# A change to a kernel

A Trainium2 kernel in raw Bass. Each change is traced through the code before it is run; then its result is given, and at the end why.

## The inputs

From the reference program:

~~~python
kernel_name = 'mk_adj_seq_d2_adj_r2_7f30c1'
~~~

The reference program's inputs, by name, type and shape:

~~~text
x: float32 [32, 256, 256]
adj: int32 [32, 256, 256]
L0_gnn_Wq: float32 [256, 256]
L0_gnn_Wk: float32 [256, 256]
L0_gnn_Wv: float32 [256, 256]
L0_gnn_Wo: float32 [256, 256]
L0_gnn_bo: float32 [256]
L0_gnn_gamma: float32 [256]
L0_gnn_beta: float32 [256]
L1_gnn_W: float32 [512, 256]
L1_gnn_b: float32 [256]
L1_gnn_gamma: float32 [256]
L1_gnn_beta: float32 [256]
~~~

## The kernel

This version passes the check below.

~~~python
from contextlib import ExitStack
import concourse.bass as bass
from concourse import mybir
F32 = mybir.dt.float32
F32R = mybir.dt.float32r
BF16 = mybir.dt.bfloat16
I32 = mybir.dt.int32
ALU = mybir.AluOpType
ACT = mybir.ActivationFunctionType
P = 128
MASKED = -(2.0 ** 100)
LN_EPS = 1e-5
DEGREE_EPS = 1e-13
def gnn_kernel(nc: bass.Bass, x, adj, Wq, Wk, Wv, Wo, bo, gamma0, beta0, W1, b1, gamma1, beta1, out):
    G, N, D = x.shape
    T = N // P
    C = D // P
    J = 2
    SCALE = float(D) ** -0.5
    ROOT = float(D) ** -0.5
    assert T == 2 and C == 2 and N == D == 256 and W1.shape[0] == J * D
    FIRST, LAST = -1, G + 2
    LOOP_FIRST = 5
    LOOP_PAIRS = (G - 3 - LOOP_FIRST) // 2
    LOOP_END = LOOP_FIRST + 2 * LOOP_PAIRS
    with ExitStack() as ctx:
        def sb(name, shape, dt=F32):
            return ctx.enter_context(nc.sbuf_tensor(name, shape, dt))
        def sem(name):
            return ctx.enter_context(nc.semaphore(name))
        def split_pair(name, shape):
            return sb(name + "_hi", shape, F32R), sb(name + "_lo", shape, F32R)
        ident = sb("ident", [P, P])
        ident_b = sb("ident_b", [P, P], BF16)
        ones_b = sb("ones_b", [P, 1], BF16)
        minus_half, eps_c = (sb(n, [P, 2 * T]) for n in ("minus_half", "eps_c"))
        wq_s, wk_s, wv_s, wo_s = (sb(n, [P, C, D]) for n in ("wq_s", "wk_s", "wv_s", "wo_s"))
        wqT, wkT, wvT = (sb(n, [P, C, D]) for n in ("wqT", "wkT", "wvT"))
        w1_s = sb("w1_s", [P, J * C, D])
        wqk_hi, wqk_lo = split_pair("wqk", [P, C, D])
        wvo_hi, wvo_lo = split_pair("wvo", [P, C, D])
        w1_hi, w1_lo = split_pair("w1", [P, J * C, D])
        bo_r, gamma0_r, beta0_r, gamma1_r, beta1_r = (
            sb(n, [P, T, D]) for n in ("bo_r", "gamma0_r", "beta0_r", "gamma1_r", "beta1_r"))
        b1_r = sb("b1_r", [P, D])
        x_s = sb("x_s", [P, 2, T, D])
        adj_s = sb("adj_s", [P, 2, T, N], I32)
        kind = sb("kind", [P, T, N], BF16)
        no_edge = sb("no_edge", [P, 2, T, N], BF16)
        maskT = sb("maskT", [P, 2, T, J, N], F32R)
        x_bo = sb("x_bo", [P, 2, T, D])
        xT_hi, xT_lo = split_pair("xT", [P, C, N])
        qT_hi, qT_lo = split_pair("qT", [P, C, N])
        v_hi, v_lo = split_pair("v", [P, T, D])
        neg_score = sb("neg_score", [P, T, N])
        neg_max = sb("neg_max", [P, T])
        prob = sb("prob", [P, T, N])
        prob_sum = sb("prob_sum", [P, 2, T])
        inv_sum = sb("inv_sum", [P, T])
        pT_hi, pT_lo = split_pair("pT", [P, T, N])
        y0 = sb("y0", [P, T, D])
        h = sb("h", [P, 2, T, D])
        h_hi, h_lo = split_pair("h", [P, T, D])
        nb_hi, nb_lo = split_pair("nb", [P, C, J * N])
        degree = sb("degree", [P, T * J])
        inv_degree = sb("inv_degree", [P, 2, T * J])
        z_a = sb("z_a", [P, T, D])
        z_b = sb("z_b", [P, T, D])
        y1 = sb("y1", [P, 2, T, D])
        square = sb("square", [P, 2 * T, D])
        ln_sum = sb("ln_sum", [P, 2, 2 * T])
        neg_mean = sb("neg_mean", [P, 2, 2 * T])
        scaled_mean = sb("scaled_mean", [P, 2, 2 * T])
        var = sb("var", [P, 2, 2 * T])
        var_eps = sb("var_eps", [P, 2 * T])
        rstd = sb("rstd", [P, 2, 2 * T])
        shift = sb("shift", [P, 2, 2 * T])
        bank = [ctx.enter_context(nc.psum_tensor(f"bank{i}", [P, 512], F32)) for i in range(8)]
        BQ, BV, BS, BZ0, BZ1, BN0, BN1, BO0 = bank
        q_ps = pT_ps = BQ
        v_ps = xT_ps = BV
        s_ps = BS
        deg_ps = BS[:, 0:T * J]
        z_ps = [BZ0, BZ1]
        o_ps = [BO0, BZ0]
        kindT_ps = BO0[:, :].bitcast(BF16)[:, 0:T * N]
        nb_ps = [BN0, BN1]
        qk_in, vo_in, w1_in, vectors_in = (sem(n) for n in ("qk_in", "vo_in", "w1_in", "vectors_in"))
        x_in = [sem("x_in0"), sem("x_in1")]
        adj_in = [sem("adj_in0"), sem("adj_in1")]
        stored = [sem("stored0"), sem("stored1")]
        zeros_set, ident_set, const_set = sem("zeros_set"), sem("ident_set"), sem("const_set")
        wT_made, wT_out, w_made, w_hi_set, w_ready = (
            sem(n) for n in ("wT_made", "wT_out", "w_made", "w_hi_set", "w_ready"))
        xT_made, kindT_made, q_made, v_made, s_made, z_made, pT_made, o_made, nb_made, deg_made = (
            sem(n) for n in ("xT_made", "kindT_made", "q_made", "v_made", "s_made", "z_made",
                             "pT_made", "o_made", "nb_made", "deg_made"))
        q_hi_set, v_hi_set, xT_hi_set, pT_hi_set, nb_hi_set, h_hi_set = (
            sem(n) for n in ("q_hi_set", "v_hi_set", "xT_hi_set", "pT_hi_set", "nb_hi_set", "h_hi_set"))
        prob_set = sem("prob_set")
        squares_set = [sem("squares0_set"), sem("squares1_set")]
        norm_set = [sem("norm0_set"), sem("norm1_set")]
        kind_set, no_edge_set, masks_set, q_lo_set, v_lo_set, xT_lo_set, pT_lo_set, nb_lo_set = (
            sem(n) for n in ("kind_set", "no_edge_set", "masks_set", "q_lo_set", "v_lo_set",
                             "xT_lo_set", "pT_lo_set", "nb_lo_set"))
        mean_set = [sem("mean0_set"), sem("mean1_set")]
        neg_mean_set = [sem("neg_mean0_set"), sem("neg_mean1_set")]
        scored, inv_sum_set, degree_set, inv_degree_set, z_a_set, z_b_set, y0_set, y1_set = (
            sem(n) for n in ("scored", "inv_sum_set", "degree_set", "inv_degree_set", "z_a_set",
                             "z_b_set", "y0_set", "y1_set"))
        x_bo_set, scaled0, h_set, h_lo_set, scaled1, out_set = (
            sem(n) for n in ("x_bo_set", "scaled0", "h_set", "h_lo_set", "scaled1", "out_set"))
        var_set = [sem("var0_set"), sem("var1_set")]
        rstd_set = [sem("rstd0_set"), sem("rstd1_set")]
        shift_set = [sem("shift0_set"), sem("shift1_set")]
        def there(c):
            return 0 <= c < G
        def wait(eng, s, value):
            if not isinstance(value, int) or value > 0:
                eng.wait_ge(s, value)
        def steps(eng, step):
            for c in range(FIRST, LOOP_FIRST):
                step(0, c)
            with eng.Fori(0, LOOP_PAIRS) as pair:
                for b in range(2):
                    step(2 * pair, LOOP_FIRST + b)
            for c in range(LOOP_END, LAST + 1):
                step(0, c)
        def dma_count(p, c):
            return 8 * p + 16 * (c // 2 + 1)
        VECTORS_IN = 16 * (5 * T + 1)
        block = ctx.enter_context(nc.Block())
        @block.sync
        def _(sp):
            def load(p, c):
                sp.dma_start(x_s[:, c % 2, :, :], x[p + c].rearrange("(t p) d -> p t d", p=P))\
                  .then_inc(x_in[c % 2], 16)
            def load_adj(p, c):
                sp.dma_start(adj_s[:, c % 2, :, :], adj[p + c].rearrange("(t p) m -> p t m", p=P))\
                  .then_inc(adj_in[c % 2], 16)
            for w, s in ((Wq, wq_s), (Wk, wk_s)):
                sp.dma_start(s[:, :, :], w.rearrange("(c p) e -> p c e", p=P)).then_inc(qk_in, 16)
            load(0, 0)
            load_adj(0, 0)
            load(0, 1)
            load_adj(0, 1)
            def step(p, c):
                if there(c + 3):
                    wait(sp, xT_made, p + c + 2)
                    wait(sp, x_bo_set, p + c + 2)
                    load(p, c + 3)
                    wait(sp, kind_set, p + c + 2)
                    load_adj(p, c + 3)
                if there(c - 3):
                    wait(sp, out_set, p + c - 2)
                    sp.dma_start(out[p + c - 3].rearrange("(t p) d -> p t d", p=P),
                                 y1[:, (c - 3) % 2, :, :]).then_inc(stored[(c - 3) % 2], 16)
            steps(sp, step)
            for s in stored:
                sp.wait_ge(s, 16 * (G // 2))
        @block.tensor
        def _(pe):
            def product(dst, lhs, rhs, first, last):
                (a_hi, a_lo), (b_hi, b_lo) = lhs, rhs
                pe.matmul(dst, a_lo, b_hi, start=first, stop=False)
                pe.matmul(dst, a_hi, b_lo, start=False, stop=False)
                return pe.matmul(dst, a_hi, b_hi, start=False, stop=last)
            pe.wait_ge(ident_set, 1)
            for n, (w, ps) in enumerate(((wq_s, BQ), (wk_s, BV), (wv_s, BS))):
                pe.wait_ge(qk_in if n < 2 else vo_in, 32)
                for k in range(C):
                    for e in range(C):
                        mm = pe.transpose(ps[:, e * D + k * P:e * D + (k + 1) * P],
                                          w[:, k, e * P:(e + 1) * P], ident[:, :])
                mm.then_inc(wT_made, 1)
            for n, (lhs, rhs, ps) in enumerate(((wqT, wkT, BZ0), (wvT, wo_s, BZ1))):
                pe.wait_ge(wT_out, 2 + n)
                for k in range(C):
                    for e in range(C):
                        mm = pe.matmul(ps[:, k * D:(k + 1) * D], lhs[:, e, k * P:(k + 1) * P],
                                       rhs[:, e, :], start=(e == 0), stop=(e == C - 1))
                mm.then_inc(w_made, 1)
            def z_tile(p, c, t):
                for j in range(J):
                    for d in range(C):
                        cols = slice(j * N + t * P, j * N + (t + 1) * P)
                        mm = product(z_ps[t][:, j * D:(j + 1) * D],
                                     (nb_hi[:, d, cols], nb_lo[:, d, cols]),
                                     (w1_hi[:, j * C + d, :], w1_lo[:, j * C + d, :]),
                                     d == 0, d == C - 1)
                mm.then_inc(z_made, 1)
            def nb_chunk(p, c, d):
                wait(pe, nb_lo_set, C * (p + c - 1) + d + 1)
                for n, part in enumerate((h_lo, h_hi)):
                    for m in range(T):
                        mm = pe.matmul(nb_ps[d][:, :], part[:, m, d * P:(d + 1) * P],
                                       maskT[:, c % 2, m, :, :].rearrange("p j n -> p (j n)"),
                                       start=(n == 0 and m == 0), stop=(n == 1 and m == T - 1))
                mm.then_inc(nb_made, 1)
            def step(p, c):
                if there(c):
                    if c == 0:
                        pe.wait_ge(w_ready, 3)
                    wait(pe, xT_lo_set, p + c + 1)
                    for d in range(C):
                        for k in range(C):
                            cols = slice(d * P, (d + 1) * P)
                            mm = product(q_ps[:, d * N:(d + 1) * N],
                                         (wqk_hi[:, k, cols], wqk_lo[:, k, cols]),
                                         (xT_hi[:, k, :], xT_lo[:, k, :]), k == 0, k == C - 1)
                    mm.then_inc(q_made, 1)
                if there(c - 2):
                    nb_chunk(p, c - 2, 1)
                if there(c):
                    for t in range(T):
                        for k in range(C):
                            rows = slice(t * P, (t + 1) * P)
                            mm = product(v_ps[:, t * D:(t + 1) * D],
                                         (xT_hi[:, k, rows], xT_lo[:, k, rows]),
                                         (wvo_hi[:, k, :], wvo_lo[:, k, :]), k == 0, k == C - 1)
                    mm.then_inc(v_made, 1)
                    wait(pe, q_lo_set, p + c + 1)
                    wait(pe, degree_set, p + c - 1)
                    for t in range(T):
                        for d in range(C):
                            rows = slice(t * P, (t + 1) * P)
                            mm = product(s_ps[:, t * N:(t + 1) * N],
                                         (qT_hi[:, d, rows], qT_lo[:, d, rows]),
                                         (xT_hi[:, d, :], xT_lo[:, d, :]), d == 0, d == C - 1)
                    mm.then_inc(s_made, 1)
                if there(c - 2):
                    wait(pe, nb_lo_set, C * (p + c - 1))
                    wait(pe, y0_set, T * min(c, G) if isinstance(p, int) else T * (p + c))
                    z_tile(p, c, 0)
                if there(c - 1):
                    wait(pe, masks_set, p + c)
                    wait(pe, scored, T * min(c + 1, G) if isinstance(p, int) else T * (p + c + 1))
                    for t in range(T):
                        for j in range(J):
                            for m in range(T):
                                mask_b = maskT[:, (c - 1) % 2, m, j, :].bitcast(BF16)[
                                    :, 2 * t * P + 1:2 * (t + 1) * P:2]
                                mm = pe.matmul(deg_ps[:, t * J + j:t * J + j + 1], mask_b, ones_b[:, :],
                                               start=(m == 0), stop=(m == T - 1))
                    mm.then_inc(deg_made, 1)
                if there(c):
                    wait(pe, prob_set, T * (p + c + 1))
                    for t in range(T):
                        for m in range(T):
                            mm = pe.transpose(pT_ps[:, m * N + t * P:m * N + (t + 1) * P],
                                              prob[:, t, m * P:(m + 1) * P], ident[:, :])
                    mm.then_inc(pT_made, 1)
                if there(c + 1):
                    wait(pe, x_in[(c + 1) % 2], dma_count(p, c + 1))
                    wait(pe, v_lo_set, p + c + 1)
                    if c == -1:
                        pe.wait_ge(wT_out, 3)
                    for t in range(T):
                        for k in range(C):
                            mm = pe.transpose(xT_ps[:, k * N + t * P:k * N + (t + 1) * P],
                                              x_s[:, (c + 1) % 2, t, k * P:(k + 1) * P], ident[:, :])
                    mm.then_inc(xT_made, 1)
                if there(c - 2):
                    wait(pe, z_b_set, T * (p + c - 2))
                    z_tile(p, c, 1)
                if there(c):
                    wait(pe, pT_lo_set, p + c + 1)
                    wait(pe, v_lo_set, p + c + 1)
                    wait(pe, masks_set, p + c + 1)
                    for t in range(T):
                        if t == 1:
                            wait(pe, z_b_set, T * (p + c - 2) + 1)
                            wait(pe, y0_set, T * (p + c))
                        for m in range(T):
                            rows = slice(t * P, (t + 1) * P)
                            mm = product(o_ps[t][:, 0:D], (pT_hi[:, m, rows], pT_lo[:, m, rows]),
                                         (v_hi[:, m, :], v_lo[:, m, :]), m == 0, m == T - 1)
                        mm.then_inc(o_made, 1)
                if there(c - 1):
                    wait(pe, h_hi_set, p + c)
                    wait(pe, h_lo_set, p + c)
                    nb_chunk(p, c - 1, 0)
                if there(c + 1):
                    wait(pe, kind_set, p + c + 2)
                    if c == -1:
                        pe.wait_ge(ident_set, 2)
                    wait(pe, y0_set, T * (p + c) + 1)
                    for t in range(T):
                        for m in range(T):
                            mm = pe.transpose(kindT_ps[:, m * N + t * P:m * N + (t + 1) * P],
                                              kind[:, t, m * P:(m + 1) * P], ident_b[:, :])
                    mm.then_inc(kindT_made, 1)
            steps(pe, step)
        @block.scalar
        def _(act):
            for w, s in ((Wv, wv_s), (Wo, wo_s)):
                act.dma_start(s[:, :, :], w.rearrange("(c p) e -> p c e", p=P)).then_inc(vo_in, 16)
            act.dma_start(w1_s[:, :, :], W1.rearrange("(c p) e -> p c e", p=P)).then_inc(w1_in, 16)
            for v, s in ((bo, bo_r), (gamma0, gamma0_r), (beta0, beta0_r), (gamma1, gamma1_r), (beta1, beta1_r)):
                for t in range(T):
                    act.dma_start(s[:, t, :], v.partition_broadcast(P)).then_inc(vectors_in, 16)
            act.dma_start(b1_r[:, :], b1.partition_broadcast(P)).then_inc(vectors_in, 16)
            act.wait_ge(w1_in, 16)
            act.activation(w1_hi[:, :, :], w1_s[:, :, :], ACT.Copy).then_inc(w_hi_set, 1)
            for n, (hi, ps) in enumerate(((wqk_hi, BZ0), (wvo_hi, BZ1))):
                act.wait_ge(w_made, n + 1)
                act.activation(hi[:, :, :].rearrange("p c n -> p (c n)"), ps[:, :], ACT.Copy)\
                   .then_inc(w_hi_set, 1)
            def flat(a):
                return a[:, :, :].rearrange("p c n -> p (c n)")
            def norm(layer, p, g, t):
                y = y0[:, t, :] if layer == 0 else y1[:, g % 2, t, :]
                col = T * layer + t
                wait(act, shift_set[layer], p + g + 1)
                act.activation(y, y, ACT.Identity, bias=shift[:, g % 2, col:col + 1],
                               scale=rstd[:, g % 2, col:col + 1]).then_inc(norm_set[layer], 1)
            def squares(layer, p, g):
                y = y0[:, :, :] if layer == 0 else y1[:, g % 2, :, :]
                wait(act, mean_set[layer], p + g + 1)
                for t in range(T):
                    col = T * layer + t
                    act.activation(square[:, col, :], y[:, t, :], ACT.Square, scale=ROOT,
                                   bias=scaled_mean[:, g % 2, col:col + 1],
                                   accum_out=var[:, g % 2, col:col + 1]).then_inc(squares_set[layer], 1)
            def step(p, c):
                if there(c - 1):
                    squares(0, p, c - 1)
                if there(c - 2):
                    wait(act, nb_made, C * (p + c - 2) + 1)
                    act.activation(nb_hi[:, 0, :], nb_ps[0][:, :], ACT.Copy).then_inc(nb_hi_set, 1)
                if there(c):
                    wait(act, q_made, p + c + 1)
                    act.activation(flat(qT_hi), q_ps[:, :], ACT.Copy).then_inc(q_hi_set, 1)
                if there(c - 2):
                    wait(act, nb_made, C * (p + c - 1))
                    act.activation(nb_hi[:, 1, :], nb_ps[1][:, :], ACT.Copy).then_inc(nb_hi_set, 1)
                if there(c - 1):
                    norm(0, p, c - 1, 0)
                if there(c):
                    wait(act, v_made, p + c + 1)
                    act.activation(flat(v_hi), v_ps[:, :], ACT.Copy).then_inc(v_hi_set, 1)
                if there(c - 1):
                    norm(0, p, c - 1, 1)
                if there(c - 3):
                    squares(1, p, c - 3)
                if there(c):
                    for t in range(T):
                        wait(act, scored, T * (p + c) + t + 1)
                        act.activation(prob[:, t, :], neg_score[:, t, :], ACT.Exp, scale=-1.0,
                                       bias=neg_max[:, t:t + 1],
                                       accum_out=prob_sum[:, c % 2, t:t + 1]).then_inc(prob_set, 1)
                    wait(act, pT_made, p + c + 1)
                    act.activation(flat(pT_hi), pT_ps[:, :], ACT.Copy).then_inc(pT_hi_set, 1)
                if there(c - 1):
                    wait(act, h_set, p + c)
                    wait(act, nb_made, C * (p + c - 1))
                    act.activation(flat(h_hi), h[:, (c - 1) % 2, :, :].rearrange("p t d -> p (t d)"),
                                   ACT.Copy).then_inc(h_hi_set, 1)
                if there(c + 1):
                    wait(act, xT_made, p + c + 2)
                    act.activation(flat(xT_hi), xT_ps[:, :], ACT.Copy).then_inc(xT_hi_set, 1)
                if there(c - 3):
                    for t in range(T):
                        norm(1, p, c - 3, t)
            steps(act, step)
        @block.vector
        def _(dve):
            def flat(a):
                return a[:, :, :].rearrange("p c n -> p (c n)")
            def low(lo, full, hi):
                return dve.tensor_tensor(lo, full, hi.bitcast(F32), ALU.subtract)
            for n, (wT, ps) in enumerate(((wqT, BQ), (wkT, BV), (wvT, BS))):
                dve.wait_ge(wT_made, n + 1)
                dve.tensor_copy(flat(wT), ps[:, :]).then_inc(wT_out, 1)
            dve.wait_ge(w_hi_set, 1)
            low(flat(w1_lo), flat(w1_s), flat(w1_hi)).then_inc(w_ready, 1)
            for n, (lo, hi, ps) in enumerate(((wqk_lo, wqk_hi, BZ0), (wvo_lo, wvo_hi, BZ1))):
                dve.wait_ge(w_hi_set, n + 2)
                low(flat(lo), ps[:, :], flat(hi)).then_inc(w_ready, 1)
            dve.wait_ge(vectors_in, VECTORS_IN)
            def mask(p, c, j):
                ins = dve.tensor_scalar(maskT[:, c % 2, :, j, :],
                                        kindT_ps.rearrange("p (m n) -> p m n", m=T),
                                        float(j + 1), None, ALU.is_equal)
                if j == J - 1:
                    ins.then_inc(masks_set, 1)
            def edge_kind(p, c):
                wait(dve, adj_in[c % 2], dma_count(p, c))
                wait(dve, kindT_made, p + c)
                wait(dve, no_edge_set, p + c)
                dve.tensor_scalar(kind[:, :, :], adj_s[:, c % 2, :, :], -1.0, 3.0, ALU.max, ALU.min)\
                   .then_inc(kind_set, 1)
            def edge_mask(p, c):
                wait(dve, kind_set, p + c + 1)
                dve.tensor_scalar(no_edge[:, c % 2, :, :], kind[:, :, :], 0.0, MASKED,
                                  ALU.is_equal, ALU.mult).then_inc(no_edge_set, 1)
            def z_first(p, c, t):
                wait(dve, z_made, T * (p + c) + t + 1)
                wait(dve, inv_degree_set, p + c + 1)
                dve.scalar_tensor_tensor(out=z_a[:, t, :], in0=z_ps[t][:, 0:D],
                                         scalar=inv_degree[:, c % 2, t * J:t * J + 1], in1=b1_r[:, :],
                                         op0=ALU.mult, op1=ALU.add).then_inc(z_a_set, 1)
            def z_second(p, c, t):
                wait(dve, z_a_set, T * (p + c) + t + 1)
                dve.scalar_tensor_tensor(out=z_b[:, t, :], in0=z_ps[t][:, D:2 * D],
                                         scalar=inv_degree[:, c % 2, t * J + 1:t * J + 2],
                                         in1=z_a[:, t, :], op0=ALU.mult, op1=ALU.add).then_inc(z_b_set, 1)
            def relu_residual(p, c, t):
                wait(dve, z_b_set, T * (p + c) + t + 1)
                wait(dve, stored[c % 2], dma_count(p, c - 2))
                dve.scalar_tensor_tensor(out=y1[:, c % 2, t, :], in0=z_b[:, t, :], scalar=0.0,
                                         in1=h[:, c % 2, t, :], op0=ALU.max, op1=ALU.add,
                                         accum_out=ln_sum[:, c % 2, T + t:T + t + 1]).then_inc(y1_set, 1)
            def attention_residual(p, c, t):
                wait(dve, o_made, T * (p + c) + t + 1)
                wait(dve, inv_sum_set, p + c + 1)
                wait(dve, x_bo_set, p + c + 1)
                wait(dve, h_set, p + c)
                dve.scalar_tensor_tensor(out=y0[:, t, :], in0=o_ps[t][:, 0:D], scalar=inv_sum[:, t:t + 1],
                                         in1=x_bo[:, c % 2, t, :], op0=ALU.mult, op1=ALU.add,
                                         accum_out=ln_sum[:, c % 2, t:t + 1]).then_inc(y0_set, 1)
            def means(layer, p, g):
                s = slice(T * layer, T * (layer + 1))
                wait(dve, (y0_set, y1_set)[layer], T * (p + g + 1))
                wait(dve, shift_set[layer], p + g - 1)
                dve.tensor_scalar(scaled_mean[:, g % 2, s], ln_sum[:, g % 2, s], -ROOT / D, None, ALU.mult)\
                   .then_inc(mean_set[layer], 1)
                dve.tensor_scalar(neg_mean[:, g % 2, s], ln_sum[:, g % 2, s], -1.0 / D, None, ALU.mult)\
                   .then_inc(neg_mean_set[layer], 1)
            def step(p, c):
                if there(c + 1):
                    edge_kind(p, c + 1)
                if there(c - 2):
                    wait(dve, nb_hi_set, C * (p + c - 2) + 1)
                    low(nb_lo[:, 0, :], nb_ps[0][:, :], nb_hi[:, 0, :]).then_inc(nb_lo_set, 1)
                if there(c):
                    wait(dve, q_hi_set, p + c + 1)
                    low(flat(qT_lo), q_ps[:, :], flat(qT_hi)).then_inc(q_lo_set, 1)
                if there(c - 2):
                    wait(dve, nb_hi_set, C * (p + c - 1))
                    low(nb_lo[:, 1, :], nb_ps[1][:, :], nb_hi[:, 1, :]).then_inc(nb_lo_set, 1)
                if there(c):
                    wait(dve, kindT_made, p + c + 1)
                    wait(dve, nb_made, C * (p + c - 1))
                    wait(dve, deg_made, p + c - 1)
                    mask(p, c, 0)
                    wait(dve, v_hi_set, p + c + 1)
                    low(flat(v_lo), v_ps[:, :], flat(v_hi)).then_inc(v_lo_set, 1)
                    dve.wait_ge(vectors_in, VECTORS_IN)
                    wait(dve, s_made, p + c + 1)
                    wait(dve, no_edge_set, p + c + 1)
                    for t in range(T):
                        dve.tensor_tensor_reduce(out=neg_score[:, t, :], in0=s_ps[:, t * N:(t + 1) * N],
                                                 in1=no_edge[:, c % 2, t, :], scale=-SCALE, scalar=3.0e38,
                                                 op0=ALU.add, op1=ALU.min,
                                                 accum_out=neg_max[:, t:t + 1]).then_inc(scored, 1)
                    mask(p, c, 1)
                if there(c - 2):
                    z_first(p, c - 2, 0)
                if there(c - 1):
                    wait(dve, deg_made, p + c)
                    dve.tensor_scalar(degree[:, :], deg_ps, DEGREE_EPS, None, ALU.add).then_inc(degree_set, 1)
                if there(c + 1):
                    edge_mask(p, c + 1)
                if there(c - 2):
                    z_second(p, c - 2, 0)
                if there(c - 1):
                    wait(dve, degree_set, p + c)
                    dve.reciprocal(inv_degree[:, (c - 1) % 2, :], degree[:, :]).then_inc(inv_degree_set, 1)
                if there(c - 2):
                    relu_residual(p, c - 2, 0)
                if there(c):
                    wait(dve, pT_hi_set, p + c + 1)
                    low(flat(pT_lo), pT_ps[:, :], flat(pT_hi)).then_inc(pT_lo_set, 1)
                    wait(dve, prob_set, T * (p + c + 1))
                    dve.reciprocal(inv_sum[:, :], prob_sum[:, c % 2, :]).then_inc(inv_sum_set, 1)
                if there(c + 1):
                    wait(dve, xT_hi_set, p + c + 2)
                    low(flat(xT_lo), xT_ps[:, :], flat(xT_hi)).then_inc(xT_lo_set, 1)
                if there(c - 2):
                    z_first(p, c - 2, 1)
                if there(c):
                    attention_residual(p, c, 0)
                if there(c - 2):
                    z_second(p, c - 2, 1)
                if there(c):
                    attention_residual(p, c, 1)
                if there(c - 2):
                    relu_residual(p, c - 2, 1)
                if there(c):
                    means(0, p, c)
                if there(c - 2):
                    means(1, p, c - 2)
            steps(dve, step)
        @block.gpsimd
        def _(pool):
            for n, m in enumerate((ident, ident_b)):
                pool.memset(m[:, :], 0.0).then_inc(zeros_set, 1)
                pool.wait_ge(zeros_set, n + 1)
                pool.affine_select(out=m[:, :], in_=m[:, :], compare_op=ALU.not_equal, fill=1.0, base=0,
                                   pattern=[[-1, P]], channel_multiplier=1).then_inc(ident_set, 1)
            pool.memset(ones_b[:, :], 1.0).then_inc(const_set, 1)
            for m, value in ((minus_half, -0.5), (eps_c, LN_EPS)):
                pool.memset(m[:, :], value).then_inc(const_set, 1)
            pool.wait_ge(const_set, 3)
            pool.wait_ge(vectors_in, VECTORS_IN)
            def statistics(layer, p, g):
                s = slice(T * layer, T * (layer + 1))
                wait(pool, squares_set[layer], T * (p + g + 1))
                pool.tensor_tensor(var_eps[:, s], var[:, g % 2, s], eps_c[:, s], ALU.add)\
                    .then_inc(var_set[layer], 1)
                wait(pool, var_set[layer], p + g + 1)
                pool.tensor_tensor(rstd[:, g % 2, s], var_eps[:, s], minus_half[:, s], ALU.pow)\
                    .then_inc(rstd_set[layer], 1)
                wait(pool, rstd_set[layer], p + g + 1)
                wait(pool, neg_mean_set[layer], p + g + 1)
                pool.tensor_tensor(shift[:, g % 2, s], neg_mean[:, g % 2, s], rstd[:, g % 2, s], ALU.mult)\
                    .then_inc(shift_set[layer], 1)
            def step(p, c):
                if there(c - 1):
                    statistics(0, p, c - 1)
                if there(c + 1):
                    g = (c + 1) % 2
                    wait(pool, x_in[g], dma_count(p, c + 1))
                    wait(pool, y0_set, T * (p + c))
                    pool.tensor_tensor(x_bo[:, g, :, :], x_s[:, g, :, :], bo_r[:, :, :], ALU.add)\
                        .then_inc(x_bo_set, 1)
                if there(c - 1):
                    g = (c - 1) % 2
                    wait(pool, norm_set[0], T * (p + c))
                    pool.tensor_tensor(y0[:, :, :], y0[:, :, :], gamma0_r[:, :, :], ALU.mult)\
                        .then_inc(scaled0, 1)
                    wait(pool, scaled0, p + c)
                    wait(pool, y1_set, T * (p + c - 2))
                    pool.tensor_tensor(h[:, g, :, :], y0[:, :, :], beta0_r[:, :, :], ALU.add)\
                        .then_inc(h_set, 1)
                if there(c - 3):
                    statistics(1, p, c - 3)
                if there(c - 1):
                    wait(pool, h_hi_set, p + c)
                    wait(pool, nb_made, C * (p + c - 1))
                    pool.tensor_tensor(h_lo[:, :, :], h[:, g, :, :], h_hi[:, :, :].bitcast(F32),
                                       ALU.subtract).then_inc(h_lo_set, 1)
                if there(c - 3):
                    y = y1[:, (c - 3) % 2, :, :]
                    wait(pool, norm_set[1], T * (p + c - 2))
                    pool.tensor_tensor(y, y, gamma1_r[:, :, :], ALU.mult).then_inc(scaled1, 1)
                    wait(pool, scaled1, p + c - 2)
                    pool.tensor_tensor(y, y, beta1_r[:, :, :], ALU.add).then_inc(out_set, 1)
            steps(pool, step)
_INS = ['x', 'adj', 'L0_gnn_Wq', 'L0_gnn_Wk', 'L0_gnn_Wv', 'L0_gnn_Wo', 'L0_gnn_bo', 'L0_gnn_gamma',
        'L0_gnn_beta', 'L1_gnn_W', 'L1_gnn_b', 'L1_gnn_gamma', 'L1_gnn_beta']
def kernel(**inputs):
    import numpy as _np
    import concourse.bacc as _bacc
    from concourse import mybir as _mybir
    from concourse.bass_utils import run_bass_kernel_spmd as _run
    nc = _bacc.Bacc("TRN2", target_bir_lowering=False, num_devices=1)
    arrays, args = {}, []
    for name in _INS:
        a = _np.ascontiguousarray(inputs[name])
        arrays[f"in_{name}_dram"] = a
        args.append(nc.dram_tensor(f"in_{name}_dram", a.shape, _mybir.dt.from_np(a.dtype),
                                   kind="ExternalInput").ap())
    args.append(nc.dram_tensor("out_dram", inputs["x"].shape, _mybir.dt.float32, kind="ExternalOutput").ap())
    gnn_kernel(nc, *args)
    r = _run(nc, [arrays], core_ids=[0])
    return r.results[0]["out_dram"]
~~~

## The check

Each version is built for the chip and then run in the instruction-level simulator with its race detector on. The run must end, and the outputs must be finite and agree with the reference within bounds. A version can fail by a data race, a semaphore race, a deadlock, NaN or inf, wrong values, a read of memory that it has not written, or a refusal by the build. The simulator fills memory that was never written with NaN and refuses most reads of bytes that still belong to an earlier tile.

## Change 1, to the kernel above

~~~diff
--- before.py
+++ after.py
@@ -118,8 +118,10 @@
         def wait(eng, s, value):
             if not isinstance(value, int) or value > 0:
                 eng.wait_ge(s, value)
-        def steps(eng, step):
-            for c in range(FIRST, LOOP_FIRST):
+        def steps(eng, step, after_first=lambda: None):
+            step(0, FIRST)
+            after_first()
+            for c in range(FIRST + 1, LOOP_FIRST):
                 step(0, c)
             with eng.Fori(0, LOOP_PAIRS) as pair:
                 for b in range(2):
@@ -160,38 +162,43 @@
                 sp.wait_ge(s, 16 * (G // 2))
         @block.tensor
         def _(pe):
-            def product(dst, lhs, rhs, first, last):
-                (a_hi, a_lo), (b_hi, b_lo) = lhs, rhs
-                pe.matmul(dst, a_lo, b_hi, start=first, stop=False)
-                pe.matmul(dst, a_hi, b_lo, start=False, stop=False)
-                return pe.matmul(dst, a_hi, b_hi, start=False, stop=last)
+            def product(dst, terms, lo_set, count):
+                for n, ((a_hi, _), (b_hi, b_lo)) in enumerate(terms):
+                    pe.matmul(dst, a_hi, b_lo, start=(n == 0), stop=False)
+                    pe.matmul(dst, a_hi, b_hi, start=False, stop=False)
+                wait(pe, lo_set, count)
+                for n, ((_, a_lo), (b_hi, _)) in enumerate(terms):
+                    mm = pe.matmul(dst, a_lo, b_hi, start=False, stop=(n == len(terms) - 1))
+                return mm
             pe.wait_ge(ident_set, 1)
-            for n, (w, ps) in enumerate(((wq_s, BQ), (wk_s, BV), (wv_s, BS))):
+            for n, (w, ps) in enumerate(((wq_s, BS), (wk_s, BN0), (wv_s, BN1))):
                 pe.wait_ge(qk_in if n < 2 else vo_in, 32)
                 for k in range(C):
                     for e in range(C):
                         mm = pe.transpose(ps[:, e * D + k * P:e * D + (k + 1) * P],
                                           w[:, k, e * P:(e + 1) * P], ident[:, :])
                 mm.then_inc(wT_made, 1)
-            for n, (lhs, rhs, ps) in enumerate(((wqT, wkT, BZ0), (wvT, wo_s, BZ1))):
-                pe.wait_ge(wT_out, 2 + n)
-                for k in range(C):
-                    for e in range(C):
-                        mm = pe.matmul(ps[:, k * D:(k + 1) * D], lhs[:, e, k * P:(k + 1) * P],
-                                       rhs[:, e, :], start=(e == 0), stop=(e == C - 1))
-                mm.then_inc(w_made, 1)
+            def weight_products():
+                for n, (lhs, rhs, ps) in enumerate(((wqT, wkT, BZ0), (wvT, wo_s, BZ1))):
+                    pe.wait_ge(wT_out, 2 + n)
+                    for k in range(C):
+                        for e in range(C):
+                            mm = pe.matmul(ps[:, k * D:(k + 1) * D], lhs[:, e, k * P:(k + 1) * P],
+                                           rhs[:, e, :], start=(e == 0), stop=(e == C - 1))
+                    mm.then_inc(w_made, 1)
             def z_tile(p, c, t):
                 for j in range(J):
-                    for d in range(C):
-                        cols = slice(j * N + t * P, j * N + (t + 1) * P)
-                        mm = product(z_ps[t][:, j * D:(j + 1) * D],
-                                     (nb_hi[:, d, cols], nb_lo[:, d, cols]),
-                                     (w1_hi[:, j * C + d, :], w1_lo[:, j * C + d, :]),
-                                     d == 0, d == C - 1)
+                    cols = slice(j * N + t * P, j * N + (t + 1) * P)
+                    mm = product(z_ps[t][:, j * D:(j + 1) * D],
+                                 [((nb_hi[:, d, cols], nb_lo[:, d, cols]),
+                                   (w1_hi[:, j * C + d, :], w1_lo[:, j * C + d, :])) for d in range(C)],
+                                 nb_lo_set, C * (p + c - 1))
                 mm.then_inc(z_made, 1)
             def nb_chunk(p, c, d):
                 wait(pe, nb_lo_set, C * (p + c - 1) + d + 1)
-                for n, part in enumerate((h_lo, h_hi)):
+                for n, part in enumerate((h_hi, h_lo)):
+                    if d == 0:
+                        wait(pe, (h_hi_set, h_lo_set)[n], p + c + 1)
                     for m in range(T):
                         mm = pe.matmul(nb_ps[d][:, :], part[:, m, d * P:(d + 1) * P],
                                        maskT[:, c % 2, m, :, :].rearrange("p j n -> p (j n)"),
@@ -200,37 +207,41 @@
             def step(p, c):
                 if there(c):
                     if c == 0:
-                        pe.wait_ge(w_ready, 3)
+                        pe.wait_ge(w_ready, 1)
                     wait(pe, xT_lo_set, p + c + 1)
                     for d in range(C):
-                        for k in range(C):
-                            cols = slice(d * P, (d + 1) * P)
-                            mm = product(q_ps[:, d * N:(d + 1) * N],
-                                         (wqk_hi[:, k, cols], wqk_lo[:, k, cols]),
-                                         (xT_hi[:, k, :], xT_lo[:, k, :]), k == 0, k == C - 1)
+                        cols = slice(d * P, (d + 1) * P)
+                        mm = product(q_ps[:, d * N:(d + 1) * N],
+                                     [((wqk_hi[:, k, cols], wqk_lo[:, k, cols]),
+                                       (xT_hi[:, k, :], xT_lo[:, k, :])) for k in range(C)], w_ready, 1)
                     mm.then_inc(q_made, 1)
                 if there(c - 2):
                     nb_chunk(p, c - 2, 1)
                 if there(c):
-                    for t in range(T):
-                        for k in range(C):
-                            rows = slice(t * P, (t + 1) * P)
-                            mm = product(v_ps[:, t * D:(t + 1) * D],
-                                         (xT_hi[:, k, rows], xT_lo[:, k, rows]),
-                                         (wvo_hi[:, k, :], wvo_lo[:, k, :]), k == 0, k == C - 1)
+                    if c == 0:
+                        pe.wait_ge(w_ready, 2)
+                    for t in range(T):
+                        rows = slice(t * P, (t + 1) * P)
+                        mm = product(v_ps[:, t * D:(t + 1) * D],
+                                     [((xT_hi[:, k, rows], xT_lo[:, k, rows]),
+                                       (wvo_hi[:, k, :], wvo_lo[:, k, :])) for k in range(C)],
+                                     xT_lo_set, p + c + 1)
                     mm.then_inc(v_made, 1)
-                    wait(pe, q_lo_set, p + c + 1)
+                    wait(pe, q_hi_set, p + c + 1)
                     wait(pe, degree_set, p + c - 1)
                     for t in range(T):
-                        for d in range(C):
-                            rows = slice(t * P, (t + 1) * P)
-                            mm = product(s_ps[:, t * N:(t + 1) * N],
-                                         (qT_hi[:, d, rows], qT_lo[:, d, rows]),
-                                         (xT_hi[:, d, :], xT_lo[:, d, :]), d == 0, d == C - 1)
+                        rows = slice(t * P, (t + 1) * P)
+                        mm = product(s_ps[:, t * N:(t + 1) * N],
+                                     [((qT_hi[:, d, rows], qT_lo[:, d, rows]),
+                                       (xT_hi[:, d, :], xT_lo[:, d, :])) for d in range(C)],
+                                     q_lo_set, p + c + 1)
                     mm.then_inc(s_made, 1)
                 if there(c - 2):
-                    wait(pe, nb_lo_set, C * (p + c - 1))
+                    if c == 2:
+                        pe.wait_ge(w_ready, 3)
+                    wait(pe, nb_hi_set, C * (p + c - 1))
                     wait(pe, y0_set, T * min(c, G) if isinstance(p, int) else T * (p + c))
+                    wait(pe, z_b_set, T * (p + c - 3) + 1)
                     z_tile(p, c, 0)
                 if there(c - 1):
                     wait(pe, masks_set, p + c)
@@ -243,6 +254,14 @@
                                 mm = pe.matmul(deg_ps[:, t * J + j:t * J + j + 1], mask_b, ones_b[:, :],
                                                start=(m == 0), stop=(m == T - 1))
                     mm.then_inc(deg_made, 1)
+                if there(c + 1):
+                    wait(pe, x_in[(c + 1) % 2], dma_count(p, c + 1))
+                    wait(pe, v_lo_set, p + c + 1)
+                    for t in range(T):
+                        for k in range(C):
+                            mm = pe.transpose(xT_ps[:, k * N + t * P:k * N + (t + 1) * P],
+                                              x_s[:, (c + 1) % 2, t, k * P:(k + 1) * P], ident[:, :])
+                    mm.then_inc(xT_made, 1)
                 if there(c):
                     wait(pe, prob_set, T * (p + c + 1))
                     for t in range(T):
@@ -250,35 +269,24 @@
                             mm = pe.transpose(pT_ps[:, m * N + t * P:m * N + (t + 1) * P],
                                               prob[:, t, m * P:(m + 1) * P], ident[:, :])
                     mm.then_inc(pT_made, 1)
-                if there(c + 1):
-                    wait(pe, x_in[(c + 1) % 2], dma_count(p, c + 1))
-                    wait(pe, v_lo_set, p + c + 1)
-                    if c == -1:
-                        pe.wait_ge(wT_out, 3)
-                    for t in range(T):
-                        for k in range(C):
-                            mm = pe.transpose(xT_ps[:, k * N + t * P:k * N + (t + 1) * P],
-                                              x_s[:, (c + 1) % 2, t, k * P:(k + 1) * P], ident[:, :])
-                    mm.then_inc(xT_made, 1)
                 if there(c - 2):
                     wait(pe, z_b_set, T * (p + c - 2))
                     z_tile(p, c, 1)
                 if there(c):
-                    wait(pe, pT_lo_set, p + c + 1)
+                    wait(pe, pT_hi_set, p + c + 1)
                     wait(pe, v_lo_set, p + c + 1)
                     wait(pe, masks_set, p + c + 1)
                     for t in range(T):
                         if t == 1:
                             wait(pe, z_b_set, T * (p + c - 2) + 1)
                             wait(pe, y0_set, T * (p + c))
-                        for m in range(T):
-                            rows = slice(t * P, (t + 1) * P)
-                            mm = product(o_ps[t][:, 0:D], (pT_hi[:, m, rows], pT_lo[:, m, rows]),
-                                         (v_hi[:, m, :], v_lo[:, m, :]), m == 0, m == T - 1)
+                        rows = slice(t * P, (t + 1) * P)
+                        mm = product(o_ps[t][:, 0:D],
+                                     [((pT_hi[:, m, rows], pT_lo[:, m, rows]),
+                                       (v_hi[:, m, :], v_lo[:, m, :])) for m in range(T)],
+                                     pT_lo_set, p + c + 1)
                         mm.then_inc(o_made, 1)
                 if there(c - 1):
-                    wait(pe, h_hi_set, p + c)
-                    wait(pe, h_lo_set, p + c)
                     nb_chunk(p, c - 1, 0)
                 if there(c + 1):
                     wait(pe, kind_set, p + c + 2)
@@ -290,7 +298,7 @@
                             mm = pe.transpose(kindT_ps[:, m * N + t * P:m * N + (t + 1) * P],
                                               kind[:, t, m * P:(m + 1) * P], ident_b[:, :])
                     mm.then_inc(kindT_made, 1)
-            steps(pe, step)
+            steps(pe, step, weight_products)
         @block.scalar
         def _(act):
             for w, s in ((Wv, wv_s), (Wo, wo_s)):
@@ -300,12 +308,6 @@
                 for t in range(T):
                     act.dma_start(s[:, t, :], v.partition_broadcast(P)).then_inc(vectors_in, 16)
             act.dma_start(b1_r[:, :], b1.partition_broadcast(P)).then_inc(vectors_in, 16)
-            act.wait_ge(w1_in, 16)
-            act.activation(w1_hi[:, :, :], w1_s[:, :, :], ACT.Copy).then_inc(w_hi_set, 1)
-            for n, (hi, ps) in enumerate(((wqk_hi, BZ0), (wvo_hi, BZ1))):
-                act.wait_ge(w_made, n + 1)
-                act.activation(hi[:, :, :].rearrange("p c n -> p (c n)"), ps[:, :], ACT.Copy)\
-                   .then_inc(w_hi_set, 1)
             def flat(a):
                 return a[:, :, :].rearrange("p c n -> p (c n)")
             def norm(layer, p, g, t):
@@ -362,22 +364,27 @@
                 if there(c - 3):
                     for t in range(T):
                         norm(1, p, c - 3, t)
-            steps(act, step)
+            def weight_hi_parts():
+                for n, (hi, ps) in enumerate(((wqk_hi, BZ0), (wvo_hi, BZ1))):
+                    act.wait_ge(w_made, n + 1)
+                    act.activation(flat(hi), ps[:, :], ACT.Copy).then_inc(w_hi_set, 1)
+                act.wait_ge(w1_in, 16)
+                act.activation(flat(w1_hi), flat(w1_s), ACT.Copy).then_inc(w_hi_set, 1)
+            steps(act, step, weight_hi_parts)
         @block.vector
         def _(dve):
             def flat(a):
                 return a[:, :, :].rearrange("p c n -> p (c n)")
             def low(lo, full, hi):
                 return dve.tensor_tensor(lo, full, hi.bitcast(F32), ALU.subtract)
-            for n, (wT, ps) in enumerate(((wqT, BQ), (wkT, BV), (wvT, BS))):
+            for n, (wT, ps) in enumerate(((wqT, BS), (wkT, BN0), (wvT, BN1))):
                 dve.wait_ge(wT_made, n + 1)
                 dve.tensor_copy(flat(wT), ps[:, :]).then_inc(wT_out, 1)
-            dve.wait_ge(w_hi_set, 1)
-            low(flat(w1_lo), flat(w1_s), flat(w1_hi)).then_inc(w_ready, 1)
-            for n, (lo, hi, ps) in enumerate(((wqk_lo, wqk_hi, BZ0), (wvo_lo, wvo_hi, BZ1))):
-                dve.wait_ge(w_hi_set, n + 2)
-                low(flat(lo), ps[:, :], flat(hi)).then_inc(w_ready, 1)
-            dve.wait_ge(vectors_in, VECTORS_IN)
+            def weight_lo_parts():
+                for n, (lo, full, hi) in enumerate(((wqk_lo, BZ0[:, :], wqk_hi), (wvo_lo, BZ1[:, :], wvo_hi),
+                                                    (w1_lo, flat(w1_s), w1_hi))):
+                    dve.wait_ge(w_hi_set, n + 1)
+                    low(flat(lo), full, flat(hi)).then_inc(w_ready, 1)
             def mask(p, c, j):
                 ins = dve.tensor_scalar(maskT[:, c % 2, :, j, :],
                                         kindT_ps.rearrange("p (m n) -> p m n", m=T),
@@ -491,7 +498,7 @@
                     means(0, p, c)
                 if there(c - 2):
                     means(1, p, c - 2)
-            steps(dve, step)
+            steps(dve, step, weight_lo_parts)
         @block.gpsimd
         def _(pool):
             for n, m in enumerate((ident, ident_b)):
~~~

### Trace

1. Diff, in order.
 - `steps` takes a callback, run once after `step(0, FIRST)`.
 - `product` takes a term list: `a_hi*b_lo` and `a_hi*b_hi` first, a wait, then `a_lo*b_hi`.
 - Setup transposes move from BQ/BV/BS to BS/BN0/BN1.
 - `weight_products` (BZ0, BZ1) becomes a callback.
 - `z_tile` waits `nb_lo_set` inside `product`; `nb_chunk` takes h_hi first, with the h waits inside for d == 0.
 - PE waits: `w_ready` 3 becomes 1, then 2 (v), then 3 (c == 2); s waits `q_hi_set`; z tile 0 waits `nb_hi_set` and a new `z_b_set`; o waits `pT_hi_set`.
 - The xT transposes move ahead of the pT transposes, without `wT_out` 3.
 - ACT and DVE weight splits become callbacks in the order wqk, wvo, w1. DVE loses its setup wait on `vectors_in`.

2. Callback order. Each engine runs step −1 and then its callback. PE at −1 makes xT (`x_in[0]` ≥ 16), then kindT after `kind_set` ≥ 1, then the weight products after `wT_out` 2 and 3. DVE makes its three copies before step −1, whose edge_kind needs only `adj_in`, and whose xT_lo needs `xT_hi_set` 1 from ACT step −1, which needs `xT_made` 1. No wait points to a later callback, so there is no cycle. ACT then waits `w_made` 1 and 2, DVE waits `w_hi_set` 1, 2, 3. SP and Pool use the default lambda.

3. Setup banks. Does removing `pe.wait_ge(wT_out, 3)` expose BV? The tuple is now `((wq_s, BS), (wk_s, BN0), (wv_s, BN1))`, so BV and BO0 have no earlier user at c = −1. The first later writes to BS (s at c = 0), BN0 (c = 1) and BN1 (c = 2) follow `pe.wait_ge(wT_out, 2 + n)` reaching 3 on the same queue. The old DVE reads are therefore over.

4. Weight splits. ACT increments `w_hi_set` for wqk, wvo, w1 as 1, 2, 3; DVE uses the same order for `w_ready`. q at c = 0 needs wqk and waits 1. v needs wvo and waits 2. z needs w1 and waits 3 at c = 2, its first trip. BZ0 is overwritten by o tile 1 at c = 0: `w_ready` 1 implies both the ACT and DVE reads ended. BZ1 is first rewritten at c = 2, after 3. ACT reads BZ0 before DVE does, and while DVE reads BZ0, ACT and PE are on BZ1. `w_made` 1 and 2 likewise keep PE off a bank being read. w1_s is reached through `w1_in` 16, then `w_hi_set` 3.

5. Accumulation. The Trainium skill's PSUM page says that `first_mm` clears the whole bank's bits on the written quadrants. Could one column half's start break the other half's sum? For q, v, s and z, all six matmuls of one half finish before the next half's `start=(n == 0)`, and only bits are cleared. With C = 2 terms each half gets 2 + 2 + 2 matmuls, the same products as before. Stop falls on the last. nb_chunk has one group over the bank, h_hi with start and h_lo with stop. Values agree up to rounding order.

6. s now starts on `q_hi_set`. Prior readers of BS are scored and degree of step c−1. At c = 1 `wait(pe, degree_set, p + c - 1)` is 0 and skipped; is scored(0) closed? PE at c = 0 waited `prob_set` 2, and ACT set it only after `scored` 1 and 2. At c = 5, degree_set ≥ 4 comes from DVE step 4, after its scored. qT_lo is read only behind `q_lo_set` c+1, and BQ is overwritten by pT only after that.

7. z tile 0, BZ0. Previous readers are z_first and z_second(c−3, 0) and attention_residual(c−1, 1). `y0_set` T*min(c, G) covers the latter. The added `z_b_set` T*(c−3)+1 is −1 at c = 2 (skipped), 1 at c = 3, and at c = G+1 is 2(G−2)+1, which is exactly tile 0 of G−2; there `y0_set` alone would stop at 2G. In the loop at c = 5 it is 2(p+2)+1, produced in DVE step p+4. It is always an earlier step, so it cannot stall forever. nb_hi is read after `nb_hi_set` C*(c−1), nb_lo after `nb_lo_set` C*(c−1), which equals both chunks of g = c−2.

8. nb buffers. ACT overwrites nb_hi chunk 0 after `nb_made` 2(c−2)+1, which PE gives after z_tile(…,1) of step c−1. The Trainium skill's TensorE page says matmuls start and complete in program order, so the readers are done.

9. nb_chunk d = 0 for g = c−1: BN0's last reader is closed by `nb_lo_set` C*(g−1)+1 (1 at g = 1). `h_hi_set` and `h_lo_set` ≥ g+1 = c match the removed `p + c`. Chunk 1 at the next step has no h wait, but PE has already passed both. ACT and Pool rewrite h parts only after `nb_made` C*(c−1), which includes chunk 1. Pool's h_lo needs h_hi and `nb_made` from earlier in PE's step, not the group now open, so no cycle forms.

10. o on `pT_hi_set`. BO0's last readers are the masks, waited with `masks_set` c+1. Tile 1 in BZ0 waits `z_b_set` 2(c−2)+1 and `y0_set` 2c. `pT_lo_set` is still waited before any pT_lo read, and so before q(c+1) rewrites BQ.

11. Moved xT. Writing BV requires v's readers gone: `v_lo_set` c+1 follows `v_hi_set`. `xT_made` c+2 lets ACT overwrite xT_hi; readers q, v, s of step c are all earlier PE instructions and complete in order. The next v writes BV only after `xT_lo_set`. Load of c+1 comes from SP step c−2, needing `xT_made` c, `x_bo_set` c, and before that `out_set` c−5: all from earlier steps. Reuse of the x_s slot still waits on `xT_made`.

12. `vectors_in` on DVE: the first DVE read of a vector tensor is b1_r at c = 2; `dve.wait_ge(vectors_in, VECTORS_IN)` inside step 0 precedes it. Pool keeps its own wait.

13. Operand legality. Same dtypes and pairings as before; `flat(w1_hi)` is a contiguous [128, 1024] view in SBUF, written as F32R by ACT and bitcast for DVE. The names `flat`, `low`, `wait` exist before the callbacks run. The constant `w_ready, 1` inside the loop is met forever after setup.

14. Weighing. No fault found. The riskiest new access is s writing BS at c = 1 behind `q_hi_set` alone; `wait(pe, prob_set, T * (p + c + 1))` in step 0 closes it. For z tile 0 at c = G+1 the added `z_b_set` line closes BZ0. The version is expected to pass.

Verdict before the run: it passes the check (chance of passing: 93 in 100).

### Result

The version passed the check.

## Why change 1 passed

A near version failed with a data race:

~~~text
PsumBankConflict: PSUM bank conflict (core 0): PE WRITE(bank3) and the earlier DVE READ(bank3) both use PSUM bank 3, partitions 0-31, and nothing orders them: the earlier instruction is DVE instruction #917 and engine PE is only synchronized with DVE instructions through #914.
[cut]
~~~

From that version to this one:

~~~diff
--- before.py
+++ after.py
@@ -242,4 +242,5 @@
                     wait(pe, nb_hi_set, C * (p + c - 1))
                     wait(pe, y0_set, T * min(c, G) if isinstance(p, int) else T * (p + c))
+                    wait(pe, z_b_set, T * (p + c - 3) + 1)
                     z_tile(p, c, 0)
                 if there(c - 1):
~~~

The weakest place is z tile 0 at c = G+1, which writes BZ0 (bank 3). The bank's last DVE readers are `z_first(p, c - 2, 0)` and `z_second(p, c - 2, 0)` of DVE step G, for graph G−2.

Up to c = G, `wait(pe, y0_set, T * min(c, G) ...)` covers such reads, because `attention_residual(c−1, 1)` follows them on DVE. At c = G+1 it still asks 2G, reached in DVE step G−1.

The old kernel held there through `wait(pe, nb_lo_set, C * (p + c - 1))`, that is 2G. DVE reaches it only in step G+1, after those reads. The change puts that wait inside `product`, behind the `a_hi` matmuls, and leaves `nb_hi_set` in front, which ACT can raise without DVE having finished them.

The added `wait(pe, z_b_set, T * (p + c - 3) + 1)` asks 2(G−2)+1, the increment of `z_second` for tile 0 of G−2.

Without it, the near version was refused: PE's write to bank 3 was unordered against DVE #917, with PE synchronised only through #914. That read is likely this `z_second`; the message does not name it.

The deciding rule is in the message, and the Trainium skill's PSUM page agrees: two engines may not be on one bank and quadrant at once.

On a chip. No chip run of this version is shown, and a pass in the simulator leaves that open.

The trace in hindsight. The forecast was right. Step 7 decided it: it named the earlier readers of BZ0, saw that at c = G+1 `y0_set` alone "would stop at 2G", and recounted the new wait as 2(G−2)+1. Step 14 repeated that closing line, though it put s on BS at c = 1 first. The near run confirms step 7's line as needed; the pass shows no race seen for s starting on `q_hi_set` or for the moved xT transposes in the simulator. Step 7 did not say that the moved `nb_lo_set` wait had given this order before.

To carry over. When a wait is moved behind the first matmuls of a product, list every earlier reader of the destination bank that it also ordered, and test the drain steps where the remaining wait's count is capped, as `min(c, G)` is here.
